# A change to a kernel

A Trainium2 kernel in raw Bass. Each change is traced through the code before it is run; then its result is given, and at the end why.

## The inputs

From the reference program:

~~~python
kernel_name = 'mk_gnn_resnorm_d4_gnn_r8_10e350'
~~~

The reference program's inputs, by name, type and shape:

~~~text
x: float32 [12500, 32]
src: int32 [200000]
dst: int32 [200000]
edge_attr_32: float32 [200000, 32]
edge_attr_4: float32 [200000, 4]
L0_gnn_beta1: float32 [1]
L0_gnn_beta2: float32 [1]
L0_gnn_beta3: float32 [1]
L1_gnn_W1: float32 [32, 64]
L1_gnn_b1: float32 [64]
L1_gnn_W2: float32 [64, 256]
L1_gnn_b2: float32 [256]
L1_gnn_si_w0: float32 [8, 8]
L1_gnn_si_w1: float32 [8, 8]
L2_gnn_lambda_max: float32 [1]
L2_gnn_cheb_W: float32 [96, 32]
L2_gnn_cheb_b: float32 [32]
L2_gnn_src_W: float32 [32, 32]
L2_gnn_src_b: float32 [32]
L2_gnn_dst_W: float32 [32, 32]
L2_gnn_dst_b: float32 [32]
L2_gnn_attn: float32 [1, 32]
L3_gnn_W_l_in: float32 [64, 32]
L3_gnn_b_l_in: float32 [64]
L3_gnn_W_r_in: float32 [64, 32]
L3_gnn_W_l_out: float32 [32, 64]
L3_gnn_b_l_out: float32 [32]
L3_gnn_W_r_out: float32 [32, 64]
~~~

## The kernel

This version passes the check below. Parts that the changes do not touch are left out, as marked.

~~~python
import concourse.bass as bass
from concourse import mybir
from contextlib import ExitStack, contextmanager
from itertools import count
F32 = mybir.dt.float32
BF16 = mybir.dt.bfloat16
I32 = mybir.dt.int32
ALU = mybir.AluOpType
ACT = mybir.ActivationFunctionType
AX = mybir.AxisListType
P = 128
N = 12500
E = 200000
D = 32
# ... lines 15 to 17 left out
U = 16
B = 4
# ... lines 20 to 23 left out
AW = 36
# ... lines 25 to 29 left out
MH = 64
# ... lines 31 to 35 left out
def psum(nc, name, shape, dt):
    return nc.psum_tensor(unique(nc, name), shape, dt)
@contextmanager
def phase(nc, *names):
    with ExitStack() as stack:
        sems = [stack.enter_context(nc.semaphore(unique(nc, n))) for n in names]
# ... lines 42 to 52 left out
def over(ap, n, shape):
    return ap.unsqueeze(n).broadcast_to(shape)
def build(nc, A, out):
    ctx = ExitStack()
    with ctx:
        def sb(name, shape, dt=F32):
            return ctx.enter_context(sbuf(nc, name, shape, dt))
# ... lines 60 to 66 left out
        ident = sb("ident", [P, P])
# ... lines 68 to 79 left out
        row = sb("row", [P, NT, W])
# ... lines 81 to 88 left out
        tally = ctx.enter_context(nc.semaphore("tally"))
        s_attr = ctx.enter_context(nc.semaphore("attributes_copied"))
        def make_constants():
            with phase(nc, "iota_done", "const_loaded") as (iota_done, const_loaded), \
# ... lines 93 to 102 left out
                def _(dve):
# ... lines 104 to 113 left out
                    nc.vector.tensor_scalar(ident[:], iof[:], pcf[:, 0:1], None, ALU.is_equal)
# ... lines 115 to 119 left out
                def _(sp):
                    sp.dma_start(negbeta[:], A["betas"].rearrange("(a b) -> a b", a=1).broadcast_to([P, 3])).then_inc(const_loaded, 16)
# ... lines 122 to 125 left out
        def count_and_order():
            CH = 16
            pe_ctx = ExitStack()
            with pe_ctx:
                s = lambda n, sh, dt=F32: pe_ctx.enter_context(sbuf(nc, n, sh, dt))
                ps = lambda n, sh: pe_ctx.enter_context(psum(nc, n, sh, F32))
# ... lines 132 to 141 left out
                with phase(nc, "dst_loaded", "srcs_copied", "onehot", "used", "hist_zero", "iota_ready") as \
                        (dst_loaded, srcs_copied, onehot, used, hist_zero, iota_ready), nc.Block() as block:
                    @block.sync
                    def _(sp):
                        sp.dma_start(dst_i[:], A["dst"].rearrange("(p c) -> p c", c=EC)).then_inc(dst_loaded, 16)
                        sp.dma_start(srcw[0:E, :].rearrange("(p c) a -> p (c a)", p=EP), A["src"].rearrange("(p c) -> p c", c=EC)).then_inc(srcs_copied, 16)
                        sp.wait_ge(srcs_copied, 16)
                        sp.dma_start(attw[0:E, :].rearrange("(p c) b -> p (c b)", p=EP * 16), A["attr"].rearrange("(p c) b -> p (c b)", p=EP * 16)).then_inc(s_attr, 16)
# ... lines 150 to 153 left out
                    def _(dve):
# ... lines 155 to 166 left out
                        with dve.Fori(0, EC // (2 * CH)) as it:
                            for h in range(2):
# ... lines 169 to 171 left out
                                nc.vector.tensor_tensor(ohh[:, h], over(iob[0:EP, 0:NT], 1, [EP, CH, NT]),
                                                        over(hi[:, bass.ds(c0, CH)], 2, [EP, CH, NT]), ALU.is_equal)
                                nc.vector.tensor_tensor(ohl[:, h], over(iob[0:EP, :], 1, [EP, CH, P]),
                                                        over(lo[:, bass.ds(c0, CH)], 2, [EP, CH, P]), ALU.is_equal)
                                dve.drain().then_inc(onehot, 1)
                    @block.tensor
                    def _(pe):
# ... lines 179 to 181 left out
                        with pe.Fori(0, EC // (2 * CH)) as it:
                            for h in range(2):
                                pe.wait_ge(onehot, 2 * it + h + 1)
                                pe.sem_inc(tally, 1)
                                for c in range(CH):
                                    last = nc.tensor.matmul(hist[:], ohh[:, h, c], ohl[:, h, c], start=False, stop=False)
                                last.then_inc(used, 1)
                        nc.tensor.matmul(hist[:], zb[:, 0:NT], zb[:], start=False, stop=True)
                with ExitStack() as st:
                    s2 = lambda n, sh, dt=F32: st.enter_context(sbuf(nc, n, sh, dt))
# ... lines 192 to 205 left out
                    pfx = st.enter_context(psum(nc, "pfx", [NT, SPLIT + 1], F32))
                    tots = st.enter_context(psum(nc, "tots", [NT, SPLIT], F32))
                    with phase(nc, "counted", "summed", "node_iota") as (counted, summed, node_iota), nc.Block() as block:
# ... lines 209 to 214 left out
                        def _(dve):
# ... lines 216 to 219 left out
                            nc.vector.tensor_tensor_scan(first[:], deg[:], z1[:].broadcast_to([NT, P]), 0.0, ALU.add, ALU.add)
                            nc.vector.tensor_reduce(cnt[:, SPLIT:SPLIT + 1], deg[:], axis=AX.X, op=ALU.add)
# ... lines 222 to 225 left out
                            nc.vector.tensor_tensor(oh, over(iocl[:], 2, [NT, SPLIT, P]), over(cls[:], 1, [NT, SPLIT, P]), ALU.is_equal)
                            dve.drain()
                            nc.vector.tensor_reduce(cnt[:, 0:SPLIT], oh, axis=AX.X, op=ALU.add)
                            nc.vector.tensor_tensor_scan(cum[:].rearrange("p b l -> p (b l)"), big[0:NT, 0:SPLIT * P],
                                                         z1[:].broadcast_to([NT, SPLIT * P]), 0.0, ALU.add, ALU.add)
                            dve.drain().then_inc(counted, 1)
                            nc.vector.tensor_tensor_scan(rowx[:], cnt[:, 0:SPLIT], z1[:].broadcast_to([NT, SPLIT]), 0.0, ALU.add, ALU.add)
                            dve.drain()
                            nc.vector.tensor_tensor(rowx[:], rowx[:], cnt[:, 0:SPLIT], ALU.subtract)
                            dve.wait_ge(summed, 1)
                            nc.vector.tensor_copy(tot[:], tots[:])
                            nc.vector.tensor_tensor(first[:], first[:], deg[:], ALU.subtract)
                            dve.drain()
                            nc.vector.tensor_scalar(first[:], first[:], pfx[:, SPLIT:SPLIT + 1], None, ALU.add)
                            nc.vector.tensor_tensor_scan(base[:], tot[:], z1[:].broadcast_to([NT, SPLIT]), 0.0, ALU.add, ALU.add)
                            dve.drain()
                            nc.vector.tensor_tensor(base[:], base[:], tot[:], ALU.subtract)
# ... lines 243 to 245 left out
                            nc.vector.tensor_tensor(base[:], base[:], rowx[:], ALU.subtract)
                            dve.drain()
                            nc.vector.tensor_tensor(cum[:], cum[:], over(base[:], 2, [NT, SPLIT, P]), ALU.add)
# ... lines 249 to 251 left out
                            nc.vector.tensor_reduce(pos[:], cum[:].rearrange("p b l -> p l b"), axis=AX.X, op=ALU.add)
# ... lines 253 to 265 left out
                    with phase(nc, "staged0", "staged1", "free0", "free1", "stored0", "stored1") as sem, nc.Block() as block:
                        staged, free, stored = sem[0:2], sem[2:4], sem[4:6]
# ... lines 268 to 277 left out
                        def _(pool):
                            for h in range(2):
                                pool.sem_inc(free[h], 1)
                            with pool.Fori(0, P // (2 * C8)) as it:
                                for h in range(2):
                                    pool.wait_ge(staged[h], 2 * it + 2)
                                    pool.sem_inc(tally, 1)
                                    for c in range(C8):
                                        nc.gpsimd.indirect_dma_start(
                                            out=order, out_offset=bass.IndirectOffsetOnAxis(ap=ix[:, h, c:c + 1], axis=0),
# ... lines 288 to 292 left out
        def load_order():
            with ExitStack() as st:
                s2 = lambda n, sh, dt=F32: st.enter_context(sbuf(nc, n, sh, dt))
# ... lines 296 to 302 left out
                tps = st.enter_context(psum(nc, "tps", [NT, P], F32))
                kps = st.enter_context(psum(nc, "kps", [P, NT], F32))
                with phase(nc, "order_loaded", "deg_ready", "transposed", "diag_ready", "spread") as \
# ... lines 306 to 310 left out
                    def _(dve):
# ... lines 312 to 318 left out
                        nc.vector.tensor_reduce(kcol[:], tps[:], axis=AX.X, op=ALU.max)
                        dve.drain()
                        nc.vector.tensor_scalar(diag[:], ident[0:NT, 0:NT], kcol[:, 0:1], None, ALU.mult).then_inc(diag_ready, 1)
# ... lines 322 to 331 left out
                        nc.vector.tensor_tensor_scan(uf[:, 1:NT + 1], nu[:], z1[:].broadcast_to([P, NT]), 0.0, ALU.add, ALU.add)
# ... lines 333 to 341 left out
                    def _(pe):
                        pe.wait_ge(deg_ready, 1)
                        nc.tensor.transpose(tps[:], degf[:], ident[:]).then_inc(transposed, 1)
# ... lines 345 to 348 left out
        def write_records():
            with sbuf(nc, "k0", [P, B], F32) as k0, sbuf(nc, "bi", [P, B], I32) as bi, \
# ... lines 351 to 353 left out
                    phase(nc, "base_ready", "rec_ready", "rec_left", "rec_stored", "win0", "win1", "win2", "win3") as sem, \
                    nc.Block() as block:
                base_ready, rec_ready, rec_left, rec_stored, window = sem[0], sem[1], sem[2], sem[3], sem[4:]
                @block.vector
                def _(dve):
# ... lines 359 to 362 left out
                    with dve.Fori(0, groups(dve)) as it:
                        ts = []
                        for b in range(B):
                            last = dve.value_load(ulim[0:1, bass.ds(dve.snap(tile, min_val=0, max_val=NT - 1) + 1, 1)], min_val=0, max_val=1 << 20)
                            with dve.If(last == it * B + b):
# ... lines 368 to 370 left out
                            nc.vector.tensor_scalar(k0[:, b:b + 1], ulimf[:, bass.ds(t, 1)], uu[:, b:b + 1], -float(U), ALU.subtract, ALU.mult)
                        dve.drain()
                        nc.vector.tensor_scalar(uu[:], uu[:], float(B), None, ALU.add)
                        for b, t in enumerate(ts):
                            nc.vector.tensor_scalar(bi[:, b:b + 1], startf[:, bass.ds(t, 1)], k0[:, b:b + 1], float(E), ALU.add, ALU.min)
                            dve.drain().then_inc(base_ready, 1)
                            nc.vector.tensor_tensor(nv[:, b:b + 1], degf[:, bass.ds(t, 1)], k0[:, b:b + 1], ALU.subtract)
                            nc.vector.tensor_scalar(nk[:, b:b + 1], kmax[:, bass.ds(t, 1)], k0[:, b:b + 1], float(U), ALU.subtract, ALU.min)
# ... lines 379 to 381 left out
                        for b, t in enumerate(ts):
# ... lines 383 to 394 left out
                def _(pool):
                    with pool.Fori(0, groups(pool)) as it:
                        for b in range(B):
                            pool.wait_ge(base_ready, B * it + b + 1)
                            pool.sem_inc(tally, 1)
                            nc.gpsimd.indirect_dma_start(out=win[:, b], out_offset=None, in_=srcw,
                                                         in_offset=bass.IndirectOffsetOnAxis(ap=bi[:, b:b + 1], axis=0)).then_inc(window[b], 16)
# ... lines 402 to 409 left out
        def load_nodes():
            with sbuf(nc, "ixs", [P, 2, G7], I32) as ixs, sbuf(nc, "xs", [P, 2, G7, D], F32) as xs, \
                    phase(nc, "staged0", "staged1", "free0", "free1", "got0", "got1") as sem, nc.Block() as block:
                staged, free, got = sem[0:2], sem[2:4], sem[4:6]
# ... lines 414 to 429 left out
                def _(pool):
                    with pool.Fori(0, NG // 2) as it:
                        for h in range(2):
                            pool.wait_ge(staged[h], it + 1)
                            pool.sem_inc(tally, 1)
                            for c in range(G7):
                                nc.gpsimd.indirect_dma_start(
                                    out=xs[:, h, c], out_offset=None, in_=A["x"],
                                    in_offset=bass.IndirectOffsetOnAxis(ap=ixs[:, h, c:c + 1], axis=0),
                                    bounds_check=N - 1, oob_is_err=False).then_inc(got[h], 16)
        def scatter_rows(dest, source, width, bound=None):
            with sbuf(nc, "ixs", [P, 2, G7], I32) as ixs, sbuf(nc, "rs", [P, 2, G7, width], F32) as rs, \
                    phase(nc, "staged0", "staged1", "free0", "free1", "stored0", "stored1") as sem, nc.Block() as block:
                staged, free, stored = sem[0:2], sem[2:4], sem[4:6]
                @block.scalar
                def _(act):
                    with act.Fori(0, NG // 2) as it:
                        for h in range(2):
# ... lines 448 to 450 left out
                            nc.scalar.copy(ixs[:, h], nid[:, bass.ds(t0, G7)]).then_inc(staged[h], 1)
                            nc.scalar.copy(rs[:, h], source[:, bass.ds(t0, G7), 0:width]).then_inc(staged[h], 1)
                @block.gpsimd
                def _(pool):
# ... lines 455 to 457 left out
                    with pool.Fori(0, NG // 2) as it:
                        for h in range(2):
                            pool.wait_ge(staged[h], 2 * it + 2)
                            pool.sem_inc(tally, 1)
                            for c in range(G7):
                                nc.gpsimd.indirect_dma_start(
                                    out=dest, out_offset=bass.IndirectOffsetOnAxis(ap=ixs[:, h, c:c + 1], axis=0),
# ... lines 465 to 473 left out
        def gather_unit(pool, it, h, full, got):
# ... lines 475 to 477 left out
            for c in range(U):
                with pool.If(nk > c):
                    nc.gpsimd.indirect_dma_start(out=g[:, h, c], out_offset=None, in_=table,
                                                 in_offset=bass.IndirectOffsetOnAxis(ap=rec[:, h, c:c + 1], axis=0)).then_inc(got, 16)
# ... lines 482 to 490 left out
        def sum_rows(dve, values, keep, t, h, valid, wp, red, cols):
            nc.vector.tensor_tensor(wp[:, h, :, 0:cols], values[:, :, 0:cols], over(keep, 2, [P, U, cols]), ALU.mult)
            dve.drain()
            nc.vector.tensor_reduce(red[:, h, 0:cols], wp[:, h, :, 0:cols].rearrange("p c f -> p f c"), axis=AX.X, op=ALU.add)
            dve.drain()
        def gather_sum():
            with sbuf(nc, "valid", [P, B, U], F32) as valid, sbuf(nc, "wp", [P, B, U, D + 1], F32) as wp, \
                    sbuf(nc, "red", [P, B, D + 1], F32) as red, \
                    phase(nc, *NAMES) as sem, nc.Block() as block:
                full, used, got = sem[0:B], sem[B:2 * B], sem[2 * B:3 * B]
# ... lines 501 to 511 left out
                def _(dve):
                    nc.vector.memset(agg[:], 0.0)
                    dve.drain()
                    total = [dve.alloc_register(unique(nc, f"rows{h}")) for h in range(B)]
# ... lines 516 to 529 left out
        def gather_attend(logits):
            with sbuf(nc, "valid", [P, B, U], F32) as valid, sbuf(nc, "wp", [P, B, U, D + 1], F32) as wp, \
                    sbuf(nc, "red", [P, B, D + 1], F32) as red, sbuf(nc, "lg", [P, B, U], F32) as lg, \
                    sbuf(nc, "pr", [P, B, U], F32) as pr, sbuf(nc, "st", [P, B, 4], F32) as st, \
                    phase(nc, *NAMES, "logits", "exps") as sem, nc.Block() as block:
                full, used, got, logits_ready, exps_ready = sem[0:B], sem[B:2 * B], sem[2 * B:3 * B], sem[-2], sem[-1]
# ... lines 536 to 546 left out
                def _(act):
                    with act.Fori(0, groups(act)) as it:
                        for h in range(B):
                            act.wait_ge(logits_ready, B * it + h + 1)
                            act.sem_inc(tally, 1)
                            nc.scalar.activation(pr[:, h], lg[:, h], ACT.Exp, bias=st[:, h, 1:2], scale=-1.0)
                            nc.scalar.activation(st[:, h, 2:3], st[:, h, 0:1], ACT.Exp, bias=st[:, h, 1:2], scale=-1.0)
                            act.drain().then_inc(exps_ready, 1)
                @block.vector
                def _(dve):
                    total = [dve.alloc_register(unique(nc, f"rows{h}")) for h in range(B)]
# ... lines 558 to 560 left out
                    with dve.Fori(0, groups(dve)) as it:
                        for h in range(B):
# ... lines 563 to 565 left out
                            logits(dve, h, over(mine, 1, [P, U, D]), wp[:, h], lg[:, h], valid[:, h])
                            dve.drain()
                            m_t = mx[:, bass.ds(t, 1)]
                            nc.vector.tensor_reduce(st[:, h, 3:4], lg[:, h], axis=AX.X, op=ALU.min)
                            nc.vector.tensor_copy(st[:, h, 0:1], m_t)
                            dve.drain()
                            nc.vector.tensor_tensor(st[:, h, 1:2], st[:, h, 3:4], st[:, h, 0:1], ALU.min)
# ... lines 573 to 575 left out
                            nc.vector.tensor_copy(m_t, st[:, h, 1:2])
                            sum_rows(dve, g[:, h], pr[:, h], t, h, valid, wp, red, D + 1)
                            own = agg[:, bass.ds(t, 1), :].rearrange("p a f -> p (a f)")
                            nc.vector.scalar_tensor_tensor(own, own, st[:, h, 2:3], red[:, h, :], ALU.mult, ALU.add)
# ... lines 580 to 586 left out
        def node_product(source, kin, weight, m, finish):
            with sbuf(nc, "stage", [P, G7, kin], F32) as stage, sbuf(nc, "xt", [kin, G7 * P], F32) as xt, \
                    psum(nc, "tp", [kin, 2, 4 * P], F32) as tp, psum(nc, "po", [P, 512], F32) as po, \
# ... lines 590 to 593 left out
                def _(act):
                    with act.Fori(0, NG) as i:
                        act.wait_ge(finished, i + 1)
                        act.sem_inc(tally, 1)
                        nc.scalar.copy(stage[:], source[:, bass.ds(i * G7, G7), :]).then_inc(staged, 1)
                        act.wait_ge(transposed, i + 1)
                        act.sem_inc(tally, 1)
                        nc.scalar.copy(xt[:, 0:4 * P], tpf[:, 0:4 * P])
                        nc.scalar.copy(xt[:, 4 * P:G7 * P], tpf[:, 4 * P:G7 * P])
                        act.drain().then_inc(copied, 1)
                @block.tensor
                def _(pe):
                    with pe.Fori(0, NG) as i:
                        pe.wait_ge(staged, i + 1)
                        pe.sem_inc(tally, 1)
                        for c in range(G7):
                            last = nc.tensor.transpose(tpf[:, c * P:(c + 1) * P], stage[:, c], ident[:])
                        last.then_inc(transposed, 1)
                        pe.wait_ge(copied, i + 1)
                        pe.sem_inc(tally, 1)
                        for c in range(G7):
                            last = nc.tensor.matmul(po[:, c * m:(c + 1) * m], xt[:, c * P:(c + 1) * P], weight, start=True, stop=True)
                        last.then_inc(product, 1)
# ... lines 617 to 624 left out
        def with_sqrt(before, after, name="root"):
# ... lines 626 to 638 left out
        def node_norms(source):
            def before(dve):
# ... lines 641 to 643 left out
                nc.vector.tensor_reduce(small[:, 0], scratch, axis=AX.X, op=ALU.add)
                dve.drain()
                nc.vector.tensor_scalar(small[:, 0], small[:, 0], EPS_NORM ** 2 / 100, None, ALU.max)
            def after(dve):
# ... lines 648 to 652 left out
                nc.vector.tensor_tensor(aux[:], source, over(small[:, 3], 2, [P, NT, D]), ALU.mult)
            with_sqrt(before, after)
        def layer_norm(prepare):
            def before(dve):
                prepare(dve)
                dve.drain()
                nc.vector.tensor_reduce(small[:, 2], scratch, axis=AX.X, op=ALU.add)
# ... lines 660 to 662 left out
                nc.vector.tensor_tensor(x[:], scratch, over(small[:, 2], 2, [P, NT, D]), ALU.subtract)
# ... lines 664 to 666 left out
                nc.vector.tensor_reduce(small[:, 3], scratch, axis=AX.X, op=ALU.add)
                dve.drain()
                nc.vector.tensor_scalar(small[:, 0], small[:, 3], 1.0 / D, EPS_LN, ALU.mult, ALU.add)
            def after(dve):
                nc.vector.reciprocal(small[:, 2], small[:, 1])
                dve.drain()
                nc.vector.tensor_tensor(x[:], x[:], over(small[:, 2], 2, [P, NT, D]), ALU.mult)
# ... lines 674 to 677 left out
                def _(dve):
                    work(dve)
        make_constants()
        count_and_order()
        load_order()
        write_records()
        load_nodes()
        own = row[:, :, 0:D]
        on_vector(lambda dve: nc.vector.tensor_copy(row[:, :, 0:D], x[:]))
        with nc.Fori(0, 3) as r:
            beta = sb_beta = small[:, 5, 0:1]
            def square(dve):
                nc.vector.tensor_copy(beta, negbeta[:, bass.ds(r, 1)])
                nc.vector.tensor_tensor(scratch, own, own, ALU.mult)
                dve.drain()
                nc.vector.tensor_reduce(small[:, 0], scratch, axis=AX.X, op=ALU.add)
                dve.drain()
                nc.vector.tensor_scalar(small[:, 0], small[:, 0], EPS_NORM ** 2 / 100, None, ALU.max)
            def start_with_self(dve):
                nc.vector.tensor_scalar(small[:, 2], small[:, 1], EPS_NORM, None, ALU.max)
                dve.drain()
                nc.vector.reciprocal(small[:, 3], small[:, 2])
                dve.drain()
                nc.vector.tensor_copy(row[:, :, RN], small[:, 3])
                nc.vector.tensor_tensor(aux[:], own, over(small[:, 3], 2, [P, NT, D]), ALU.mult)
                dve.drain()
                nc.vector.tensor_tensor(scratch, aux[:], aux[:], ALU.mult)
                nc.vector.tensor_copy(agg[:], row[:, :, 0:D + 1])
                dve.drain()
                nc.vector.tensor_reduce(mx[:], scratch, axis=AX.X, op=ALU.add)
                dve.drain()
                nc.vector.tensor_scalar(mx[:], mx[:], beta, None, ALU.mult)
            with_sqrt(square, start_with_self)
            def cosine(dve, h, mine, wp, lg, valid):
                nc.vector.tensor_tensor(wp[:, :, 0:D], g[:, h, :, 0:D], mine, ALU.mult)
                dve.drain()
                nc.vector.tensor_reduce(lg, wp[:, :, 0:D], axis=AX.X, op=ALU.add)
                dve.drain()
                nc.vector.tensor_tensor(lg, lg, g[:, h, :, RN], ALU.mult)
                masked(dve, lg, valid, beta)
            scatter_rows(table, row, W)
            gather_attend(cosine)
            def divide(dve):
                nc.vector.reciprocal(small[:, 2], agg[:, :, D])
                dve.drain()
                nc.vector.tensor_tensor(row[:, :, 0:D], agg[:, :, 0:D], over(small[:, 2], 2, [P, NT, D]), ALU.mult)
            on_vector(divide)
        layer_norm(lambda dve: nc.vector.tensor_tensor(scratch, x[:], row[:, :, 0:D], ALU.add))
        on_vector(lambda dve: nc.vector.tensor_copy(row[:, :, 0:D], x[:]))
        scatter_rows(table, row, W)
        lin = big[:, 2 * NT * D:3 * NT * D].rearrange("p (t f) -> p t f", f=D)
# ... lines 729 to 746 stand in the diff
                    sp.dma_start(selfw[0:8, 0:8], A["si_w0"]).then_inc(weights_loaded, 16)
# ... lines 748 to 761 stand in the diff
        def messages_in(dve):
            a4 = agg[:, :, 0:D]
            nc.vector.tensor_scalar(scratch2, lin, 1.0 / 8 ** 0.5, None, ALU.mult)
            dve.drain()
            nc.vector.scalar_tensor_tensor(scratch2, a4, 0.25, scratch2, ALU.mult, ALU.add)
            dve.drain()
            nc.vector.tensor_tensor(scratch[:, :, 0:8], x[:, :, 0:8], scratch2[:, :, 0:8], ALU.add)
            for m in range(3):
                nc.vector.tensor_tensor(scratch[:, :, 8 + m:D:3], x[:, :, 8 + m:D:3], scratch2[:, :, 8 + 8 * m:16 + 8 * m], ALU.add)
        layer_norm(messages_in)
        dinv, lam = small[:, 4], small[:, 5, 0:4]
        cat = big[:].rearrange("p (t f) -> p t f", f=3 * D)
        with ExitStack() as st:
            s2 = lambda n, sh, dt=F32: st.enter_context(sbuf(nc, n, sh, dt))
            cw = s2("cw", [3 * D, D])
            cb = s2("cb", [P, D])
            fw = s2("fw", [D, 2 * D])
            fb = s2("fb", [P, 2 * D])
            att = s2("att", [P, D])
            hc = s2("hc", [P, NT, D])
            with phase(nc, "weights_loaded") as (weights_loaded,), nc.Block() as block:
                @block.sync
                def _(sp):
                    spread = lambda a, n: a.rearrange("(a b) -> a b", a=1).broadcast_to([P, n])
                    sp.dma_start(cw[:], A["cheb_W"]).then_inc(weights_loaded, 16)
                    sp.dma_start(cb[:], spread(A["cheb_b"], D)).then_inc(weights_loaded, 16)
                    sp.dma_start(fw[:, 0:D], A["src_W"]).then_inc(weights_loaded, 16)
                    sp.dma_start(fw[:, D:2 * D], A["dst_W"]).then_inc(weights_loaded, 16)
                    sp.dma_start(fb[:, 0:D], spread(A["src_b"], D)).then_inc(weights_loaded, 16)
                    sp.dma_start(fb[:, D:2 * D], spread(A["dst_b"], D)).then_inc(weights_loaded, 16)
                    sp.dma_start(att[:], A["attn"].broadcast_to([P, D])).then_inc(weights_loaded, 16)
                    sp.dma_start(lam[:, 0:1], spread(A["lambda_max"], 1)).then_inc(weights_loaded, 16)
                    sp.wait_ge(weights_loaded, 16 * 8)
            def degrees(dve):
                nc.vector.tensor_scalar(small[:, 0], degf[:], 1.0, None, ALU.max)
                nc.vector.reciprocal(lam[:, 1:2], lam[:, 0:1])
                dve.drain()
                nc.vector.tensor_scalar(lam[:, 1:2], lam[:, 1:2], 2.0, None, ALU.mult)
                dve.drain()
                nc.vector.tensor_scalar(lam[:, 2:3], lam[:, 1:2], -1.0, None, ALU.add)
                nc.vector.tensor_scalar(lam[:, 3:4], lam[:, 1:2], -1.0, None, ALU.mult)
            def scaled(dve):
                nc.vector.reciprocal(dinv, small[:, 1])
                dve.drain()
                nc.vector.tensor_tensor(row[:, :, 0:D], x[:], over(dinv, 2, [P, NT, D]), ALU.mult)
                nc.vector.tensor_copy(cat[:, :, 0:D], x[:])
            with_sqrt(degrees, scaled)
            scatter_rows(table, row, W)
            gather_sum()
            def first_term(dve):
                c1 = cat[:, :, D:2 * D]
                nc.vector.tensor_tensor(c1, agg[:, :, 0:D], over(dinv, 2, [P, NT, D]), ALU.mult)
# ... lines 814 to 817 left out
                nc.vector.tensor_tensor(row[:, :, 0:D], c1, over(dinv, 2, [P, NT, D]), ALU.mult)
# ... lines 819 to 821 left out
            def second_term(dve):
                c2 = cat[:, :, 2 * D:3 * D]
                nc.vector.tensor_tensor(c2, agg[:, :, 0:D], over(dinv, 2, [P, NT, D]), ALU.mult)
# ... lines 825 to 828 left out
                nc.vector.scalar_tensor_tensor(c2, c2, 2.0, x[:], ALU.mult, ALU.subtract)
            on_vector(second_term)
            def relu_bias(dve, tiles, prod):
                nc.vector.tensor_tensor(hc[:, tiles, :], prod, over(cb[:], 1, [P, G7, D]), ALU.add)
# ... lines 833 to 835 left out
            def both(dve, tiles, prod):
                nc.vector.tensor_tensor(row[:, tiles, 0:D], prod[:, :, 0:D], over(fb[:, 0:D], 1, [P, G7, D]), ALU.add)
                nc.vector.tensor_tensor(aux[:, tiles, :], prod[:, :, D:2 * D], over(fb[:, D:2 * D], 1, [P, G7, D]), ALU.add)
# ... lines 839 to 844 left out
            def additive(dve, h, mine, wp, lg, valid):
# ... lines 846 to 850 left out
                nc.vector.tensor_tensor(e, e, over(att[:], 1, [P, U, D]), ALU.mult)
                dve.drain()
                nc.vector.tensor_reduce(lg, e, axis=AX.X, op=ALU.add)
# ... lines 854 to 856 left out
            def attended(dve):
                nc.vector.tensor_scalar(small[:, 2], agg[:, :, D], 0.0, None, ALU.is_equal)
                dve.drain()
                nc.vector.tensor_tensor(small[:, 2], small[:, 2], agg[:, :, D], ALU.add)
                dve.drain()
                nc.vector.reciprocal(small[:, 3], small[:, 2])
                dve.drain()
                nc.vector.tensor_tensor(scratch, agg[:, :, 0:D], over(small[:, 3], 2, [P, NT, D]), ALU.mult)
                dve.drain()
                nc.vector.tensor_tensor(scratch, scratch, x[:], ALU.add)
            layer_norm(attended)
        with ExitStack() as st:
            s2 = lambda n, sh, dt=F32: st.enter_context(sbuf(nc, n, sh, dt))
            win_ = s2("w_in", [2 * D, MH])
            bin_ = s2("b_in", [P, MH])
            wout = s2("w_out", [MH, 2 * D])
            bout = s2("b_out", [P, D])
            hid = s2("hid", [P, NT, MH])
            with phase(nc, "weights_loaded") as (weights_loaded,), nc.Block() as block:
                @block.sync
                def _(sp):
                    spread = lambda a, n: a.rearrange("(a b) -> a b", a=1).broadcast_to([P, n])
                    sp.dma_start(win_[0:D, :], A["W_l_in_T"]).then_inc(weights_loaded, 16)
                    sp.dma_start(win_[D:2 * D, :], A["W_r_in_T"]).then_inc(weights_loaded, 16)
                    sp.dma_start(bin_[:], spread(A["b_l_in"], MH)).then_inc(weights_loaded, 16)
                    sp.dma_start(wout[:, 0:D], A["W_l_out_T"]).then_inc(weights_loaded, 16)
                    sp.dma_start(wout[:, D:2 * D], A["W_r_out_T"]).then_inc(weights_loaded, 16)
                    sp.dma_start(bout[:], spread(A["b_l_out"], D)).then_inc(weights_loaded, 16)
                    sp.wait_ge(weights_loaded, 16 * 6)
            on_vector(lambda dve: nc.vector.tensor_copy(row[:, :, 0:D], x[:]))
            scatter_rows(table, row, W)
            gather_sum()
            ax = big[:, 0:NT * 2 * D].rearrange("p (t f) -> p t f", f=2 * D)
            def beside(dve):
                nc.vector.tensor_copy(ax[:, :, 0:D], agg[:, :, 0:D])
                nc.vector.tensor_copy(ax[:, :, D:2 * D], x[:])
            on_vector(beside)
            def relu_in(dve, tiles, prod):
                nc.vector.tensor_tensor(hid[:, tiles, :], prod, over(bin_[:], 1, [P, G7, MH]), ALU.add)
                dve.drain()
                nc.vector.tensor_scalar(hid[:, tiles, :], hid[:, tiles, :], 0.0, None, ALU.max)
            node_product(ax, 2 * D, win_[:], MH, relu_in)
            def outs(dve, tiles, prod):
                nc.vector.tensor_copy(row[:, tiles, 0:D], prod[:, :, 0:D])
                nc.vector.tensor_tensor(aux[:, tiles, :], prod[:, :, D:2 * D], over(bout[:], 1, [P, G7, D]), ALU.add)
            node_product(hid, MH, wout[:], 2 * D, outs)
            scatter_rows(table, row, W)
            gather_sum()
            def last_sum(dve):
                nc.vector.tensor_tensor(scratch, agg[:, :, 0:D], aux[:], ALU.add)
                dve.drain()
                nc.vector.tensor_tensor(scratch, scratch, x[:], ALU.add)
            layer_norm(last_sum)
# ... lines 910 to 916 stand in the diff
    with ExitStack() as st:
        s2 = lambda n, sh, dt=F32: st.enter_context(sbuf(nc, n, sh, dt))
        ea = s2("ea", [P, B, U, AW])
        valid = s2("valid", [P, U])
        sh = s2("sh", [P, U, 4])
# ... lines 922 to 942 stand in the diff
                    for h in range(B):
                        load_record(sp, it, h, full[h], used[h])
            @block.gpsimd
            def _(pool):
                with pool.Fori(0, groups(pool)) as it:
                    for h in range(B):
                        pool.wait_ge(full[h], 16 * (it + 1))
                        pool.sem_inc(tally, 1)
                        nc.gpsimd.indirect_dma_start(out=ea[:, h].rearrange("p a b -> p (a b)"), out_offset=None, in_=attw,
                                                     in_offset=bass.IndirectOffsetOnAxis(ap=rec[:, h, R_BASE:R_BASE + 1], axis=0)).then_inc(attr[h], 16)
                        gather_unit(pool, it, h, full[h], got[h])
            @block.tensor
            def _(pe):
                def turn(nk, h, s, n):
# ... lines 957 to 972 stand in the diff
                    with pe.If(nk > 4 * s):
# ... lines 974 to 988 stand in the diff
                        turn(nk, h, 0, n)
                        for s in range(1, S):
                            turn(nk, h, s, n + s)
                            hide(nk, s - 1, n + s - 1)
                        hide(nk, S - 1, n + S - 1)
                        for s in range(S):
                            weigh(nk, s, n + s)
# ... lines 996 to 1006 stand in the diff
                    act.wait_ge(hidden, n + 3)
# ... lines 1008 to 1014 stand in the diff
                act.sem_inc(hidden_relu, 2)
                with act.Fori(0, groups(act)) as it:
                    for h in range(B):
                        act.wait_ge(full[h], 16 * (it + 1))
# ... lines 1019 to 1024 stand in the diff
                            relu(nk, s - 1, n + s - 1)
                        relu(nk, S - 1, n + S - 1)
            @block.vector
            def _(dve):
                nc.vector.memset(agg[:], 0.0)
                nc.vector.memset(t1[:], 0.0)
                dve.drain()
                total = [dve.alloc_register(unique(nc, f"rows{h}")) for h in range(B)]
                for h in range(B):
                    dve.reg_mov(total[h], 0)
                    dve.sem_inc(used[h], 1)
                dve.sem_inc(weights_used, 2)
                with dve.Fori(0, groups(dve)) as it:
                    for h in range(B):
                        t = wait_rows(dve, h, it, full[h], got[h], total)
                        nk = dve.value_load(rec[0:1, h, R_NK:R_NK + 1], min_val=0, max_val=U)
                        nc.vector.tensor_scalar(valid[:], iota16[:], rec[:, h, R_NV:R_NV + 1].bitcast(F32), None, ALU.is_lt)
                        dve.wait_ge(attr[h], 16 * (it + 1))
                        dve.sem_inc(tally, 1)
                        dve.drain()
                        nc.vector.tensor_tensor(sh[:], ea[:, h, :, D:D + 4], over(valid[:], 2, [P, U, 4]), ALU.mult)
                        nc.vector.tensor_copy(zz[:, :, 16:24], g[:, h, :, 0:8])
                        nc.vector.memset(part[:], 0.0)
                        dve.drain()
                        vec = g[:, h, :, 8:D].rearrange("p c (i m) -> p c i m", m=3)
                        nc.vector.tensor_tensor(vm[:], vec, over(sh[:, :, 1:4], 2, [P, U, 8, 3]), ALU.mult)
                        nc.vector.tensor_tensor(v0[:].rearrange("p m c i -> p c i m"), vec,
                                                sh[:, :, 0:1].unsqueeze(3).broadcast_to([P, U, 8, 3]), ALU.mult)
                        nc.vector.tensor_tensor(zz[:, :, 0:8], g[:, h, :, 0:8], over(sh[:, :, 0], 2, [P, U, 8]), ALU.mult)
                        dve.drain()
                        nc.vector.tensor_reduce(zz[:, :, 8:16], vm[:], axis=AX.X, op=ALU.add)
                        dve.drain()
                        for s in range(S):
                            n = S * (B * it + h) + s
                            dve.wait_ge(weights, n + 5)
                            dve.sem_inc(tally, 1)
                            with dve.If(nk > 4 * s):
                                c4 = slice(4 * s, 4 * s + 4)
                                nc.vector.tensor_tensor(p1[:], wps[:, s % 2, :, 0:192].rearrange("p c (r o) -> p c r o", o=8),
                                                        over(zz[:, c4], 3, [P, 4, 24, 8]), ALU.mult)
                                for m in range(3):
                                    nc.vector.tensor_tensor(p2[:, m].rearrange("p (c i) o -> p c i o", c=4),
                                                            wps[:, s % 2, :, 192:256].rearrange("p c (i o) -> p c i o", o=8),
                                                            over(v0[:, m, c4], 3, [P, 4, 8, 8]), ALU.mult)
                                dve.drain().then_inc(weights_used, 1)
                                nc.vector.tensor_reduce(part[:, s, 0:8], p1[:, :, 0:16].rearrange("p c r o -> p o c r"), axis=AX.XY, op=ALU.add)
                                nc.vector.tensor_reduce(t1[:, c4], p1[:, :, 16:24].rearrange("p c i o -> p c o i"), axis=AX.X, op=ALU.add)
                                nc.vector.tensor_reduce(part[:, s, 8:D].rearrange("p (m o) -> p m o", m=3),
                                                        p2[:].rearrange("p m r o -> p m o r"), axis=AX.X, op=ALU.add)
                                dve.drain()
                            with dve.Else():
                                dve.drain().then_inc(weights_used, 1)
                        dve.drain()
                        for m in range(3):
                            nc.vector.tensor_tensor(tm[:, m], t1[:], over(sh[:, :, 1 + m], 2, [P, U, 8]), ALU.mult)
                        dve.drain()
                        nc.vector.tensor_reduce(part[:, S, 8:D].rearrange("p (m o) -> p m o", m=3),
                                                tm[:].rearrange("p m c o -> p m o c"), axis=AX.X, op=ALU.add)
                        dve.drain()
                        nc.vector.tensor_reduce(red[:], part[:].rearrange("p s f -> p f s"), axis=AX.X, op=ALU.add)
# ... lines 1085 to 1090 left out
_PLAIN = {
    "x": "x", "src": "src", "dst": "dst", "W1": "L1_gnn_W1", "b1": "L1_gnn_b1", "W2": "L1_gnn_W2", "b2": "L1_gnn_b2",
# ... lines 1093 to 1097 left out
def kernel(**inputs):
# ... lines 1099 to 1101 left out
    arrays = {name: np.ascontiguousarray(inputs[of]) for name, of in _PLAIN.items()}
    arrays |= {name: np.ascontiguousarray(np.asarray(inputs[of]).T) for name, of in _TURNED.items()}
    arrays["betas"] = np.concatenate([np.asarray(inputs[f"L0_gnn_beta{i}"]) for i in (1, 2, 3)])
    arrays["attr"] = np.concatenate([np.asarray(inputs["edge_attr_32"]), np.asarray(inputs["edge_attr_4"])], axis=1)
# ... lines 1106 to 1111 left out
~~~

## The check

Each version is built for the chip and then run in the instruction-level simulator with its race detector on. The run must end, and the outputs must be finite and agree with the reference within bounds. A version can fail by a data race, a semaphore race, a deadlock, NaN or inf, wrong values, a read of memory that it has not written, or a refusal by the build. The simulator fills memory that was never written with NaN and refuses most reads of bytes that still belong to an earlier tile. The race detector takes semaphore waits and drains, with what follows from them, as order. Queue order serves between TensorE's matmuls and transposes, except in the row-tile case below; on another engine it does not order a compute instruction's write after an earlier compute instruction's read, whatever the distance. It also counts as data races, when nothing orders them, two engines on one PSUM bank and 32-partition quadrant, reads included; two matmuls from different row tiles of one tiling mode into one bank and quadrant; and two Pool instructions in which different Q7 cores both read or both write the same 16 partitions, the cores being counted from each operand's start partition. A wait on an engine's compute instruction covers its earlier compute instructions. Most reads of SBUF or PSUM bytes last written under another tensor's name are refused, padding included.

## Change 1, to the kernel above

~~~diff
--- before.py
+++ after.py
@@ -729,18 +729,36 @@
         with ExitStack() as st:
             s2 = lambda n, sh, dt=F32: st.enter_context(sbuf(nc, n, sh, dt))
             selfw = s2("selfw", [D, D])
-            w1 = s2("w1", [D, MH])
-            w2 = s2("w2", [MH + 1, 4, 64])
-            b1 = s2("b1", [MH, 1])
-            ht = s2("ht", [MH + 1, 4, 512])
+            w1 = s2("w1", [P, 2, P])
+            w2 = s2("w2", [P, 4, 64])
+            b1 = s2("b1", [P, 1])
+            b2 = s2("b2", [3, 4, 64])
+            b2b = s2("b2b", [3, 3, 4 * 64], BF16)
+            b2s = s2("b2s", [3, 4 * 64], BF16)
+            b2t = s2("b2t", [3, 3, 4 * 64])
+            ones3 = s2("ones3", [3, P], BF16)
+            LOADS = 1 + 24 + 4 + 2 * 5 + 4
             with phase(nc, "zeroed", "weights_loaded") as (zeroed, weights_loaded), nc.Block() as block:
                 @block.vector
                 def _(dve):
                     nc.vector.memset(selfw[:], 0.0)
-                    nc.vector.memset(ht[MH:MH + 1], 1.0)
+                    nc.vector.memset(w1[:], 0.0)
+                    nc.vector.memset(ones3[:], 1.0)
                     dve.drain().then_inc(zeroed, 1)
-                    dve.wait_ge(weights_loaded, 16 * (1 + 24 + 2 + 8))
+                    dve.wait_ge(weights_loaded, 16 * LOADS)
                     nc.vector.tensor_scalar(w2[:, 1], w2[:, 1], 1.0 / 3 ** 0.5, None, ALU.mult)
+                    nc.vector.tensor_scalar(b2[:, 1], b2[:, 1], 1.0 / 3 ** 0.5, None, ALU.mult)
+                    dve.drain()
+                    left = b2[:].rearrange("p k c -> p (k c)")
+                    for k in range(3):
+                        nc.vector.tensor_copy(b2b[:, k], left)
+                        dve.drain()
+                        nc.vector.tensor_tensor(left, left, b2b[:, k], ALU.subtract)
+                        nc.vector.tensor_scalar(b2t[:, k], b2b[:, k], ident[0:3, k:k + 1], None, ALU.mult)
+                        dve.drain()
+                    nc.vector.tensor_reduce(left, b2t[:].rearrange("p k c -> p c k"), axis=AX.X, op=ALU.add)
+                    dve.drain()
+                    nc.vector.tensor_copy(b2s[:], left)
                 @block.sync
                 def _(sp):
                     sp.wait_ge(zeroed, 1)
@@ -748,14 +766,18 @@
                     for m in range(3):
                         for i in range(8):
                             sp.dma_start(selfw[8 + 3 * i + m:9 + 3 * i + m, 8 + 8 * m:16 + 8 * m], A["si_w1"][i:i + 1, :]).then_inc(weights_loaded, 16)
-                    sp.dma_start(w1[:], A["W1"]).then_inc(weights_loaded, 16)
-                    sp.dma_start(b1[:], A["b1"].rearrange("(a b) -> a b", b=1)).then_inc(weights_loaded, 16)
+                    for c in range(4):
+                        sp.dma_start(w1[D * c:D * (c + 1), c // 2, MH * (c % 2):MH * (c % 2 + 1)], A["W1"]).then_inc(weights_loaded, 16)
                     w2_in = A["W2"].rearrange("h (k c) -> h k c", k=4)
                     b2_in = A["b2"].rearrange("(z k c) -> z k c", z=1, k=4)
+                    for half in range(2):
+                        rows = slice(MH * half, MH * (half + 1))
+                        sp.dma_start(b1[rows], A["b1"].rearrange("(a b) -> a b", b=1)).then_inc(weights_loaded, 16)
+                        for k, of in enumerate((0, 3, 1, 2)):
+                            sp.dma_start(w2[rows, k], w2_in[:, of]).then_inc(weights_loaded, 16)
                     for k, of in enumerate((0, 3, 1, 2)):
-                        sp.dma_start(w2[0:MH, k], w2_in[:, of]).then_inc(weights_loaded, 16)
-                        sp.dma_start(w2[MH:MH + 1, k], b2_in[:, of]).then_inc(weights_loaded, 16)
-                    sp.wait_ge(weights_loaded, 16 * (1 + 24 + 2 + 8))
+                        sp.dma_start(b2[:, k], b2_in[:, of].broadcast_to([3, 64])).then_inc(weights_loaded, 16)
+                    sp.wait_ge(weights_loaded, 16 * LOADS)
                     sp.wait_ge(s_attr, 16)
             node_product(x, D, selfw[:], D, lambda dve, tiles, prod: nc.vector.tensor_copy(lin[:, tiles, :], prod))
             edge_messages(nc, locals())
@@ -910,7 +932,7 @@
         scatter_rows(out, x, D, bound=N - 1)
 def edge_messages(nc, v):
     tally, g, rec, agg, iota16, attw, ident = (v[k] for k in ("tally", "g", "rec", "agg", "iota16", "attw", "ident"))
-    w1, w2, b1, ht = v["w1"], v["w2"], v["b1"], v["ht"]
+    w1, w2, b1, b2s, ones3 = (v[k] for k in ("w1", "w2", "b1", "b2s", "ones3"))
     groups, load_record, gather_unit, wait_rows = (v[k] for k in ("groups", "load_record", "gather_unit", "wait_rows"))
     S = U // 4
     w2f = w2[:].rearrange("h k c -> h (k c)")
@@ -922,21 +944,23 @@
         zz = s2("zz", [P, U, 24])
         v0 = s2("v0", [P, 3, U, 8])
         vm = s2("vm", [P, U, 8, 3])
-        et = s2("et", [D, 2, 512])
+        ep = s2("ep", [P, 2, U * D])
+        et = s2("et", [P, 2, P])
+        ht = s2("ht", [P, 4, 2, P])
         p1 = s2("p1", [P, 4, 24, 8])
         p2 = s2("p2", [P, 3, 32, 8])
         t1 = s2("t1", [P, U, 8])
         tm = s2("tm", [P, 3, U, 8])
         part = s2("part", [P, S + 1, D])
         red = s2("red", [P, D])
-        etp = st.enter_context(psum(nc, "etp", [D, 2, 512], F32))
-        hps = st.enter_context(psum(nc, "hps", [MH, 2, 512], F32))
+        etp = st.enter_context(psum(nc, "etp", [P, 2, 512], F32))
+        hps = st.enter_context(psum(nc, "hps", [P, 2, 512], F32))
         wps = st.enter_context(psum(nc, "wps", [P, 2, 4, 256], F32))
         names = v["NAMES"] + [f"attr{b}" for b in range(B)] + \
-            ["turned", "turned_copied", "hidden", "hidden_relu", "weights", "weights_used"]
+            ["packed", "turned", "turned_copied", "hidden", "hidden_relu", "weights", "weights_used"]
         with phase(nc, *names) as sem, nc.Block() as block:
             full, used, got, attr = (sem[B * k:B * (k + 1)] for k in range(4))
-            turned, turned_copied, hidden, hidden_relu, weights, weights_used = sem[4 * B:]
+            packed, turned, turned_copied, hidden, hidden_relu, weights, weights_used = sem[4 * B:]
             @block.sync
             def _(sp):
                 with sp.Fori(0, groups(sp)) as it:
@@ -957,16 +981,16 @@
                     with pe.If(nk > 4 * s):
                         pe.wait_ge(turned_copied, n + 1)
                         pe.sem_inc(tally, 1)
-                        for c in range(4):
-                            last = nc.tensor.transpose(etp[:, s % 2, c * P:(c + 1) * P], ea[:, h, 4 * s + c, 0:D], ident[:])
-                        last.then_inc(turned, 1)
+                        nc.tensor.transpose(etp[:, s % 2, 0:P], ep[:, h % 2, 4 * s * D:4 * (s + 1) * D], ident[:]).then_inc(turned, 1)
                     with pe.Else():
                         pe.drain().then_inc(turned, 1)
                 def hide(nk, s, n):
                     with pe.If(nk > 4 * s):
                         pe.wait_ge(turned_copied, n + 3)
                         pe.wait_ge(hidden_relu, n + 1)
-                        nc.tensor.matmul(hps[:, s % 2], w1[:], et[:, s % 2], start=True, stop=True).then_inc(hidden, 1)
+                        for c in range(2):
+                            last = nc.tensor.matmul(hps[:, s % 2, c * P:(c + 1) * P], w1[:, c], et[:, s % 2], start=True, stop=True)
+                        last.then_inc(hidden, 1)
                     with pe.Else():
                         pe.drain().then_inc(hidden, 1)
                 def weigh(nk, s, n):
@@ -974,15 +998,18 @@
                         pe.wait_ge(hidden_relu, n + 3)
                         pe.wait_ge(weights_used, n + 1)
                         for c in range(4):
-                            last = nc.tensor.matmul(wps[:, s % 2, c], ht[:, s, c * P:(c + 1) * P], w2f, start=True, stop=True)
+                            rows = slice(MH * (c % 2), MH * (c % 2 + 1))
+                            nc.tensor.matmul(wps[:, s % 2, c], ht[rows, s, c // 2], w2f[rows], start=True, stop=False)
+                            last = nc.tensor.matmul(wps[:, s % 2, c], ones3[:], b2s[:], start=False, stop=True)
                         last.then_inc(weights, 1)
                     with pe.Else():
                         pe.drain().then_inc(weights, 1)
+                pe.sem_inc(turned, 5)
                 pe.sem_inc(hidden, 2)
                 pe.sem_inc(weights, 4)
                 with pe.Fori(0, groups(pe)) as it:
                     for h in range(B):
-                        pe.wait_ge(attr[h], 16 * (it + 1))
+                        pe.wait_ge(packed, B * it + h + 1)
                         pe.sem_inc(tally, 1)
                         nk = pe.value_load(rec[0:1, h, R_NK:R_NK + 1], min_val=0, max_val=U)
                         n = S * (B * it + h)
@@ -996,11 +1023,11 @@
             @block.scalar
             def _(act):
                 def copy(nk, s, n):
-                    act.wait_ge(turned, n + 1)
+                    act.wait_ge(turned, n + 6)
                     act.wait_ge(hidden, n + 1)
                     act.sem_inc(tally, 1)
                     with act.If(nk > 4 * s):
-                        nc.scalar.copy(et[:, s % 2], etp[:, s % 2]).then_inc(turned_copied, 1)
+                        nc.scalar.copy(et[:, s % 2], etp[:, s % 2, 0:P]).then_inc(turned_copied, 1)
                     with act.Else():
                         act.drain().then_inc(turned_copied, 1)
                 def relu(nk, s, n):
@@ -1008,7 +1035,7 @@
                     act.wait_ge(weights, n + 1)
                     act.sem_inc(tally, 1)
                     with act.If(nk > 4 * s):
-                        nc.scalar.activation(ht[0:MH, s], hps[:, s % 2], ACT.Relu, bias=b1[:, 0:1]).then_inc(hidden_relu, 1)
+                        nc.scalar.activation(ht[:, s].rearrange("p c n -> p (c n)"), hps[:, s % 2, 0:2 * P], ACT.Relu, bias=b1[:, 0:1]).then_inc(hidden_relu, 1)
                     with act.Else():
                         act.drain().then_inc(hidden_relu, 1)
                 act.sem_inc(turned_copied, 2)
@@ -1019,6 +1046,9 @@
                         act.sem_inc(tally, 1)
                         nk = act.value_load(rec[0:1, h, R_NK:R_NK + 1], min_val=0, max_val=U)
                         n = S * (B * it + h)
+                        act.wait_ge(attr[h], 16 * (it + 1))
+                        act.wait_ge(turned, n + 1)
+                        nc.scalar.activation(ep[:, h % 2].rearrange("p (c f) -> p c f", f=D), ea[:, h, :, 0:D], ACT.Copy).then_inc(packed, 1)
                         copy(nk, 0, n)
                         for s in range(1, S):
                             copy(nk, s, n + s)
~~~

### Trace

1. The diff, hunk by hunk.
   - Weight block: `w1` becomes [128,2,128] and `w2` [128,4,64]. `b1` is duplicated on both halves. `b2`, `b2b`, `b2s`, `b2t` and `ones3` are new, `ht` leaves, and `LOADS` replaces 35.
   - DMA loads: four diagonal blocks of `w1`, two halves of `b1` and `w2`, and `b2` broadcast to three partitions.
   - `edge_messages` header: names only.
   - Tensors: `ep` [128,2,512], `et` [128,2,128], `ht` [128,4,2,128]; `etp` and `hps` span 128 partitions; semaphore `packed` is new.
   - PE: one transpose per step, two `hide` matmuls, eight `weigh` matmuls; `turned` starts at 5; the `attr` wait becomes a `packed` wait.
   - ACT: `turned` offset 6, smaller copy, wider relu, and a pack with waits on `attr` and `turned`.

2. Load count. `LOADS = 1 + 24 + 4 + 2 * 5 + 4` is 43. The code issues 1 `si_w0`, 24 `si_w1`, 4 `w1`, per half 1 `b1` and 4 `w2`, and 4 `b2`, which is 43. Both waits ask for 688. `memset(w1[:], 0.0)` precedes `zeroed`, which SP awaits before the loads.

3. Does the bias split compute the right rows? After `b2[:, 1]` is scaled there is a drain. For each k, `b2b[:, k]` is the bf16 rounding of the residual. The residual is then reduced, and `b2t[:, k]` keeps only row k through `ident[0:3, k:k+1]`. The reduce over k leaves row p holding part p, which is exactly bf16. Each rewrite of `left` follows a drain after its earlier reader, and the reduce reads `b2t` after a drain. The output of the subtraction and of the reduce is fp32. Three rows times ones rebuild about 24 bits of bias. All of `b2t` is written before it is read.

4. Packing layout. Step s transposes 128 columns of `ep`, so etp partition 32c+f holds feature f of edge c. `w1[32c:32c+32, c//2, 64*(c%2):...]` sends edge c to output partitions 64*(c%2) onward under stationary c//2. `hide` writes c//2 to hps columns 128*(c//2). The relu keeps that order, and `weigh` reads `ht[rows, s, c // 2]` with rows at 64*(c%2). Edges 0, 1, 2, 3 therefore map to (low,0), (high,0), (low,1), (high,1). The operands `ht[rows]` and `w2f[rows]` start on the same partition, 0 or 64, and the bias operands both start at 0.

5. `ep` reuse. With record r and n = 4r, ACT waits `turned >= n + 1`. Starting from 5, this means 4(r-1) transposes are done, i.e. records 0 to r-2. Record 0 asks 1 and record 1 asks 5; both are met by the initial 5. Record 2 asks 9, so record 0's four transposes are finished before slot 0 is rewritten. B is 4, so `h % 2` continues alternating across trips.

6. `copy` waits `turned >= n + 6`, which is n+1 transposes beyond the base of 5: the current one. `et` reuse: `hidden >= n + 1` with base 2 means hide n-2 is done. `etp` reuse: `turned_copied >= n + 1` with base 2 means copy n-2 is done. `ht` reuse: `weights >= n + 1` with base 4 means weigh n-4, the same slot s, is done.

7. PE no longer waits on `attr`. Does it still see a valid `rec`, and is ACT's read of `ea` finished before the next load? ACT waits `full[h]` and `attr[h]`, then packs and increments `packed`; PE waits for B*it+h+1 before its `value_load`. For the return path, DVE waits `weights` for all four steps, and PE raises these after its `packed` wait, even in the Else arms. DVE's `used` increment stands in left-out lines; with that at the record's end, as the preset of `used` in the vector block suggests, the `ea` read is covered through weights and `packed`. The same chain orders the next `attr[h]` increment after ACT's wait.

8. Can the new order stall? Record r on ACT packs first, needing from PE only transposes of r-2, which precede there. PE then turns 0, ACT copies 0, PE turns 1 and hides 0, and so on. `weigh` needs DVE's `weights_used`, preset to 2. No wait depends on something behind it. At the last record the same values shift by 4 per record.

9. Are new reads finite and written? The pack reads all 16 rows of `ea`, where the transposes took only needed steps. The gather fills the full row of 16*36, and DVE already multiplies all 16 rows' columns D:D+4. The mask alone would not stop a NaN there. Filling of `attw` past E is in left-out lines. Skipped steps leave their part of `ht` and `et` unread, since the same `nk > 4 * s` guards all engines.

10. PSUM space: `etp` 2 banks, `hps` 2, `wps` 2*4*256*4 = 8 KiB or 4; total 8, unchanged. SBUF in the message phase: the outer part gains about 7 KiB and loses 8 of `ht`; the inner gains 4 (`ep`) plus 4 (`ht`) minus 3 (`et`). The net is about +4 KiB; the total cannot be formed from the printed lines.

11. Accumulation bits in `wps`. One bank holds c=0 and c=1. The sequence is main c=0 (start), bias c=0 (add), main c=1 (start clears the bank's bits, not data), bias c=1 (add on its own columns). Group 0 is closed before the clear, and the Trainium skill's PSUM page says only bits are cleared. In `hps` the second start clears bits of a finished result only.

12. Row tiles. Main c=0 uses rows 0 to 63 and main c=1 rows 64 to 127, both in 64-row tiling, writing the same bank and all four quadrants. Is this the forbidden pair? Between them stands `nc.tensor.matmul(wps[:, s % 2, c], ones3[:], b2s[:], ...)` with K=3, which needs a 32-row tile: another tiling mode. Every two mains have such a matmul between them, c=1 to c=2 as well. Neighbouring matmuls are always of different modes, and the race named by the check is for tiles of one mode; queue order then links main 0 to bias 0 to main 1. The Trainium skill's TensorE page states that matmuls start and end in program order, while its PSUM page warns that different row tiles must not share a bank at once. It does not say that a mode change separates them, so this remains the open risk.

13. Weighing. Counts, layouts, slot reuse and operand rules all close. The riskiest access is main c=1 into the bank of main c=0; the interposed `ones3` matmul of another mode is the line that closes it. If the detector ignores that separation, a data race would come first. The forecast is a pass, with that doubt.

Verdict before the run: it passes the check (chance of passing: 64 in 100).

### Result

The version failed with a data race.

~~~text
PsumBankConflict: PSUM bank conflict (core 0): PE WRITE(wps_191) and the earlier PE WRITE(wps_191) both use PSUM bank 4, partitions 0-31, and nothing orders them: the earlier instruction is PE instruction #1815 and engine PE is only synchronized with PE instructions through #1810. PSUM collision: two Tensor Engine matmuls from different row tiles (stationary operands at SBUF partitions 0 and 64, tiling mode 64x128) write the same PSUM bank quadrant (partitions 0-127 and 0-127) without ordering. The PE array runs different row tiles of one tiling mode concurrently; on trn2 this is NRT error 1004 (PSUM_COLLISION) at 4 or more fp32 columns per matmul and silently wrong sums at 1-2 columns.
Prior Instruction I-3403 :  PE Matmult wait:S[weights_used_214]>=R[PE_tmp_3400] out=[dt.float32@wps_191_set:[[2048, 128], [1, 256]]] in=[dt.float32@w2_156_set:[[256, 64], [1, 256]], dt.float32@ht_182_set:[[1024, 64], [1, 128]]] start_tensor_calc=True stop_tensor_calc=False tile_size=(64, 128) tile_position=(0, 0) 
Current Instruction I-3405 :  PE Matmult out=[dt.float32@wps_191_set+256:[[2048, 128], [1, 256]]] in=[dt.float32@w2_156_set+16384:[[256, 64], [1, 256]], dt.float32@ht_182_set+65536:[[1024, 64], [1, 128]]] start_tensor_calc=True stop_tensor_calc=False tile_size=(64, 128) tile_position=(64, 0) 
~~~

## Trying a fix

I-3403 is the `c = 0` matmul of `weigh`, tile position (0, 0). I-3405 is `c = 1`, position (64, 0), writing `wps` 256 columns on. At 256 fp32 columns per edge both lie in bank 4. The changed `rows` alternates with `c % 2`, so each 512-column bank receives both row tiles of mode 64x128. Step 12 named this pair but cleared it wrongly: the `ones3` matmul between them gives no order, since PE is synchronized only through #1810. A repair must give each bank one row tile. Placing edges by `c // 2` in `w1` and reading them likewise in `weigh` puts edges 0 and 1 on the low rows, 2 and 3 on the high, and leaves the vector engine's reads of `wps` alone. The `c = 2` and `c = 3` pair is mended too.

~~~diff
--- before.py
+++ after.py
@@ -768,5 +768,5 @@
                             sp.dma_start(selfw[8 + 3 * i + m:9 + 3 * i + m, 8 + 8 * m:16 + 8 * m], A["si_w1"][i:i + 1, :]).then_inc(weights_loaded, 16)
                     for c in range(4):
-                        sp.dma_start(w1[D * c:D * (c + 1), c // 2, MH * (c % 2):MH * (c % 2 + 1)], A["W1"]).then_inc(weights_loaded, 16)
+                        sp.dma_start(w1[D * c:D * (c + 1), c % 2, MH * (c // 2):MH * (c // 2 + 1)], A["W1"]).then_inc(weights_loaded, 16)
                     w2_in = A["W2"].rearrange("h (k c) -> h k c", k=4)
                     b2_in = A["b2"].rearrange("(z k c) -> z k c", z=1, k=4)
@@ -999,6 +999,6 @@
                         pe.wait_ge(weights_used, n + 1)
                         for c in range(4):
-                            rows = slice(MH * (c % 2), MH * (c % 2 + 1))
-                            nc.tensor.matmul(wps[:, s % 2, c], ht[rows, s, c // 2], w2f[rows], start=True, stop=False)
+                            rows = slice(MH * (c // 2), MH * (c // 2 + 1))
+                            nc.tensor.matmul(wps[:, s % 2, c], ht[rows, s, c % 2], w2f[rows], start=True, stop=False)
                             last = nc.tensor.matmul(wps[:, s % 2, c], ones3[:], b2s[:], start=False, stop=True)
                         last.then_inc(weights, 1)
~~~

Banks 4 and 6 now take only rows 0 to 63, banks 5 and 7 only rows 64 to 127, on every step. Edge c goes through stationary `c % 2` to half `c // 2`, and `weigh` reads that same place, so values keep their order. Counts, waits and space are unchanged. The bias matmul is of another mode and did not trip the check against the first main. What remains is a later fault hidden by the stop, such as unprinted `attw` filling or record reuse. Chance of passing: 85 in 100.

The patched version passed the check.

The run confirms that one row tile of mode 64x128 per bank satisfies the check, and the patch cures the reported fault. "A repair must give each bank one row tile" is too strong: a real wait between the two would also order them. "Banks 5 and 7 only rows 64 to 127" is wrong: the `ones3` matmul, on rows 0 to 2, writes there too. The try's argument that the bias matmul "did not trip the check against the first main" does not reach these banks, since both matmuls of that pair start at partition 0. In banks 5 and 7 the bias matmul at partition 0 and the main matmul at partition 64 still share a bank with no wait between them; they are of different modes, and the check's rule counts only row tiles of one mode. The pass settles nothing about that pair on a chip.

## Why change 1 failed

The deciding rule stands in the check's text and in the Trainium skill's PSUM page: different row tiles of one tiling mode may not write one bank and quadrant unordered. Queue order does not serve for such a pair, and a matmul of another mode between them supplied no order that the check counts.

Before the change each `weigh` matmul contracted all 65 rows of `ht` from partition 0, so no second row tile existed.

The skill gives error 1004 on trn2 at four or more fp32 columns. Whether the `ones3` matmul would keep the original pair apart on a chip was not run.

The trace in hindsight. Step 12 found the exact pair, then dismissed it: "Neighbouring matmuls are always of different modes, and the race named by the check is for tiles of one mode; queue order then links main 0 to bias 0 to main 1." The check's rule is about two matmuls, not neighbours, and it excludes different row tiles of one tiling mode in one bank and quadrant from queue order. That a change of mode orders them was assumed with no rule behind it. Step 13 then leaned on the same assumption, though it named the data race as the likely failure. Reading `rows` beside `wps[:, s % 2, c]` decided the case before the run.

Step 12's "c=1 to c=2 as well" is moot: c=2 writes the next bank. The load count of 43 in step 2 is right. The edge mapping of step 4 holds for the failing version; the patched version sends edges 0 and 1 to the low half, 2 and 3 to the high.

To carry over. When a change splits a contraction into row tiles, list each matmul's stationary start partition beside its PSUM bank, and treat any two of one tiling mode from different row tiles that share a bank and quadrant without a wait or an explicit drain between them as a conflict, even with a matmul of another mode issued between them.
